# A change to a kernel

A Trainium2 kernel in Tile for eight cores. Each change is traced through the code before it is run; then its result is given, and at the end why.

## The inputs

From the reference program:

~~~python
kernel_name = 'mk_conv_preact_d2_conv_nchw256_r2_dc9fe8'
~~~

The reference program's inputs, by name, type and shape, before any split over the cores:

~~~text
x: bfloat16 [2, 128, 128, 128]
L0_conv_Wa: bfloat16 [128, 128]
L0_conv_ba: bfloat16 [128]
L0_conv_Wb: bfloat16 [128, 128]
L0_conv_bb: bfloat16 [128]
L0_conv_Wg: bfloat16 [128, 128]
L0_conv_bg: bfloat16 [128]
L0_conv_Wo: bfloat16 [128, 128]
L0_conv_bo: bfloat16 [128]
L1_conv_w_off: bfloat16 [18, 128, 3, 3]
L1_conv_b_off: bfloat16 [18]
L1_conv_w_def: bfloat16 [128, 128, 3, 3]
~~~

## The kernel

This version passes the check below.

~~~python
from concourse import bass, mybir
from concourse.kernels.custom_comms.operand import get_peer_info
from concourse.libnrt import ArmIdentity
from concourse.masks import make_identity
BF = mybir.dt.bfloat16
F32 = mybir.dt.float32
ACT = mybir.ActivationFunctionType
ALU = mybir.AluOpType
H = 128
W = 128
C = 128
CL = 16
RQ = 32
RS = RQ + 6
ZW = 138
NBX = 22
NB = 23
BYS = [(0, 3), (3, 8)]
GB = [(e - a) * NB - 1 for a, e in BYS]
GP = [(e - a) * NB + (e - a) * NB % 2 for a, e in BYS]
ZPB = NB + 1 + 128
NCLS = 24
WIN = 120
MTS = 153
RAD = 2
EPS = 1e-5
THRESH = 2.0
I32 = mybir.dt.int32
NARM = 128
PIECES = [(0, 2), (2, 4), (4, 5), (5, 6), (6, 7), (7, 8)]
PA = {ArmIdentity(k, n=NARM).logical: ArmIdentity(k, n=NARM).pa for k in range(NARM)}
def input_shard_spec():
    return {"x": (None, ("core_a", "core_b", "hbm"), None, None)}
def kernel(tc, ins, outs):
    nc = tc.nc
    x = ins["x"]
    out = outs[0]
    with (
        tc.sbuf_pool(name="const", bufs=1) as const,
        tc.sbuf_pool(name="keep", bufs=1) as keep,
        tc.psum_pool(name="psum", bufs=1) as psum,
    ):
        def ps_f(name):
            return psum.tile([128, 512], F32, name=name, tag="f", bufs=5)
        def ps_t(name):
            return psum.tile([128, 1024], BF, name=name, tag="t", bufs=3)
        stage0 = tc.sbuf_pool(name="stage0", bufs=1)
        s0 = stage0.__enter__()
        xin = s0.tile([128, 2, CL, W], BF, name="xin")
        for g in range(4):
            for b in range(2):
                nc.sync.dma_start(
                    out=xin[:, b, 4 * g:4 * g + 4, :],
                    in_=x[b, 4 * g:4 * g + 4, :, :].rearrange("c h w -> h c w"),
                )
        wts = const.tile([128, 4, 128], BF, name="wts")
        bias = const.tile([128, 3], BF, name="bias")
        bbc = const.tile([128, 128], BF, name="bbc")
        boff = const.tile([1, 18], BF, name="boff")
        w18 = s0.tile([18, C, 9], BF, name="w18")
        wdn = s0.tile([128, C, 9], BF, name="wdn")
        for i, n in enumerate(["Wa", "Wg", "Wb"]):
            nc.scalar.dma_start(out=wts[:, i, :], in_=ins["L0_conv_" + n][:, :])
        for i, n in enumerate(["ba", "bg", "bo"]):
            nc.scalar.dma_start(out=bias[:, i:i + 1], in_=ins["L0_conv_" + n][:].unsqueeze(1))
        nc.scalar.dma_start(out=bbc[:], in_=ins["L0_conv_bb"][:].partition_broadcast(128))
        nc.scalar.dma_start(out=wts[:, 3, :], in_=ins["L0_conv_Wo"][:, :])
        nc.sync.dma_start(out=w18[:], in_=ins["L1_conv_w_off"][:, :, :, :].rearrange("j c a b -> j c (a b)"))
        nc.sync.dma_start(out=boff[:], in_=ins["L1_conv_b_off"][:].unsqueeze(0))
        nc.sync.dma_start(out=wdn[:], in_=ins["L1_conv_w_def"][:, :, :, :].rearrange("o c a b -> o c (a b)"))
        ident = const.tile([128, 128], BF, name="ident")
        make_identity(nc, ident[:])
        ones = const.tile([128, 128], F32, name="ones")
        nc.vector.memset(ones[:], 1.0 / 128.0)
        warm = const.tile([128, 1], BF, name="warm")
        nc.vector.memset(warm[:], 0.0)
        nc.scalar.activation(warm[:], warm[:], ACT.Sigmoid)
        mts = [keep.tile([128, NCLS * MTS + 8], BF, name="mt%d" % i) for i in range(3)]
        nc.vector.memset(mts[0][:], 0.0)
        e0 = const.tile([128, 128], BF, name="e0")
        nc.vector.memset(e0[:], 0.0)
        nc.vector.memset(e0[0:1, :], 1.0)
        z = keep.tile([128, 40, ZW], BF, name="z")
        zp = [keep.tile([128, 24, ZPB], BF, name="zp%d" % i) for i in range(2)]
        x1c = keep.tile([128, RQ, W], BF, name="x1c")
        osb = x1c
        x1t = keep.tile([128, 3 + 2 * H + 3, CL], BF, name="x1t")
        far = const.tile([128, 2], F32, name="far")
        nc.gpsimd.memset(far[:], 0.0)
        fars = const.tile([128, 8, 2], F32, name="fars")
        dcol = const.tile([128, 5], F32, name="dcol")
        mhalf = const.tile([128, 8], F32, name="mhalf")
        nc.gpsimd.memset(mhalf[:], -0.5)
        for d in range(5):
            nc.gpsimd.memset(dcol[:, d:d + 1], float(RAD - d))
        nc.gpsimd.memset(x1t[:, 0:3, :], 0.0)
        nc.gpsimd.memset(x1t[:, 259:262, :], 0.0)
        zd = tc.dram_tile([RS, ZW, C], BF, name="zd")
        zero = s0.tile([RS, 7 * C], BF, name="zero")
        nc.gpsimd.memset(zero[:], 0.0)
        nc.gpsimd.dma_start(out=zd[:, 0:3, :].rearrange("r w c -> r (w c)"), in_=zero[:, 0:3 * C])
        nc.gpsimd.dma_start(out=zd[:, 131:ZW, :].rearrange("r w c -> r (w c)"), in_=zero[:])
        recv = s0.tile([128, 8, RS * CL], BF, name="recv")
        ssend = const.tile([128, 8, 6, 4], F32, name="ssend")
        srecv = const.tile([128, 8, 24], F32, name="srecv")
        for S in range(8):
            b, q = S // 4, S % 4
            nc.gpsimd.memset(ssend[:, S, 2, :], -1.0e30 if q == 0 else 0.0)
            nc.gpsimd.memset(ssend[:, S, 3, :], -1.0e30 if q == 3 else 0.0)
            nc.gpsimd.memset(ssend[:, S, 4, :], float(b))
            nc.gpsimd.memset(ssend[:, S, 5, :], float(RQ * q))
        emask = const.tile([128, 32], F32, name="emask")
        nc.gpsimd.tensor_copy(emask[:], ident[:, 0:32])
        expand = const.tile([128, 32, 4], F32, name="expand")
        nc.gpsimd.tensor_copy(expand[:], ident[:, 0:32].unsqueeze(2).to_broadcast([128, 32, 4]))
        stat1 = const.tile([128, 8, 2], F32, name="stat1")
        stat2 = const.tile([128, 8, 2], F32, name="stat2")
        sc1 = const.tile([128, 2, 8], F32, name="sc1")
        sc2 = const.tile([128, 2, 8], F32, name="sc2")
        with tc.sbuf_pool(name="l0", bufs=2) as l0:
            gms = {}
            def comb_a(mv, u0, n):
                me, va = mv[:, u0:u0 + n, 0], mv[:, u0:u0 + n, 1]
                sq = l0.tile([128, 8], F32, name="sq")
                nc.gpsimd.tensor_tensor(sq[:, 0:n], me, me, op=ALU.mult)
                nc.gpsimd.tensor_tensor(va, sq[:, 0:n], va, op=ALU.add)
                ps = ps_t("pst")[:].bitcast(F32)
                nc.tensor.matmul(ps[:, 0:2 * n], lhsT=ones[:], rhs=mv[:, u0:u0 + n, :].rearrange("p n s -> p (n s)"), start=True, stop=True)
                gms[0] = ps
            def comb_b(u0, n, sc, negmean):
                gm = l0.tile([128, 16], F32, name="gm")
                nc.scalar.activation(gm[:, 0:2 * n], gms[0][:, 0:2 * n], ACT.Copy)
                gv = gm[:, 0:2 * n].rearrange("p (n s) -> p n s", s=2)
                sq = l0.tile([128, 8], F32, name="sq")
                nm = l0.tile([128, 8], F32, name="nm")
                nc.gpsimd.tensor_tensor(sq[:, 0:n], gv[:, :, 0], gv[:, :, 0], op=ALU.mult)
                nc.gpsimd.tensor_tensor(sq[:, 0:n], gv[:, :, 1], sq[:, 0:n], op=ALU.subtract)
                nc.gpsimd.tensor_scalar(sq[:, 0:n], sq[:, 0:n], 0.0, EPS, op0=ALU.max, op1=ALU.add)
                ins = nc.gpsimd.tensor_tensor(sc[:, 0, u0:u0 + n], sq[:, 0:n], mhalf[:, 0:n], op=ALU.pow)
                dst = sc[:, 1, u0:u0 + n] if negmean else nm[:, 0:n]
                nc.gpsimd.tensor_scalar(dst, gv[:, :, 0], -1.0, None, op0=ALU.mult)
                if not negmean:
                    nc.gpsimd.tensor_tensor(sc[:, 1, u0:u0 + n], dst, sc[:, 0, u0:u0 + n], op=ALU.mult)
                return ins
            def xu(u):
                return xin[:, u % 2, 4 * (u // 2):4 * (u // 2) + 4, :]
            def stats1(u):
                bs = l0.tile([128, 6], F32, name="bs")
                nc.vector.bn_stats(bs[:], xu(u).rearrange("p c w -> p (c w)"))
                nc.vector.bn_aggr(stat1[:, u, :], bs[:])
            live = {}
            def stage_a(u):
                ptr = ps_t("ptr")
                for j in range(4):
                    nc.tensor.transpose(ptr[:, j * 128:(j + 1) * 128], xu(u)[:, j, :], ident[:])
                pT = l0.tile([128, 512], BF, name="pT")
                nc.vector.tensor_scalar(pT[:], ptr[:, 0:512], sc1[:, 0, u:u + 1], sc1[:, 1, u:u + 1], op0=ALU.mult, op1=ALU.add)
                live[u] = [pT]
            def stage_b(u):
                pT, = live[u]
                pa = ps_f("pa")
                nc.tensor.matmul(pa[:], lhsT=wts[:, 0, :], rhs=pT[:], start=True, stop=True)
                pb = ps_f("pb")
                for j in range(4):
                    nc.tensor.matmul(pb[:, j * 128:(j + 1) * 128], lhsT=pT[:, j * 128:(j + 1) * 128], rhs=wts[:, 2, :], start=True, stop=True)
                pg = ps_f("pg")
                nc.tensor.matmul(pg[:], lhsT=wts[:, 1, :], rhs=pT[:], start=True, stop=True)
                aT = l0.tile([128, 512], BF, name="aT")
                nc.scalar.activation(aT[:], pa[:], ACT.Identity, bias=bias[:, 0:1])
                bm = l0.tile([128, 4, 128], BF, name="bm")
                pbv = pb[:].rearrange("p (c l) -> p c l", c=4)
                if u % 2:
                    nc.scalar.activation(bm[:], pbv, ACT.Copy)
                else:
                    nc.vector.tensor_tensor(bm[:], pbv, bbc[:].unsqueeze(1).to_broadcast([128, 4, 128]), op=ALU.add)
                gT = l0.tile([128, 512], BF, name="gT")
                nc.scalar.activation(gT[:], pg[:], ACT.Sigmoid, bias=bias[:, 1:2])
                live[u] = [aT, bm, gT]
            def stage_c(u):
                aT, bm, gT = live[u]
                pab = ps_f("pab")
                if u % 2:
                    nc.tensor.matmul(pab[:], lhsT=bbc[:], rhs=aT[:], start=True, stop=False)
                for j in range(4):
                    nc.tensor.matmul(pab[:, j * 128:(j + 1) * 128], lhsT=bm[:, j, :], rhs=aT[:, j * 128:(j + 1) * 128], start=(u % 2 == 0), stop=(j == 3 or u % 2 == 0))
                m = l0.tile([128, 512], BF, name="m")
                nc.vector.tensor_tensor(m[:], pab[:], gT[:], op=ALU.mult)
                live[u] = [m]
            def stage_d(u):
                m, = live.pop(u)
                b, g = u % 2, u // 2
                po = ps_f("po")
                nc.tensor.matmul(po[:], lhsT=wts[:, 3, :], rhs=m[:], start=True, stop=False)
                for j in range(4):
                    nc.tensor.matmul(po[:, j * 128:(j + 1) * 128], lhsT=xu(u)[:, j, :], rhs=ident[:], start=False, stop=(j == 3))
                nc.scalar.activation(
                    x1t[:, 3 + 128 * b:131 + 128 * b, 4 * g:4 * g + 4].rearrange("p h c -> p c h"),
                    po[:].rearrange("p (c h) -> p c h", c=4), ACT.Identity, bias=bias[:, 2:3])
                bs2 = l0.tile([128, 6], F32, name="bs2")
                nc.vector.bn_stats(bs2[:], po[:])
                nc.vector.bn_aggr(stat2[:, u, :], bs2[:])
                nc.gpsimd.tensor_tensor(stat2[:, u, 0:1], stat2[:, u, 0:1], bias[:, 2:3], op=ALU.add)
            def fill(u0, u1):
                g0, g1 = u0 // 2, u1 // 2
                for b in range(2):
                    nc.gpsimd.tensor_copy(
                        ssend[:, 4 * b:4 * b + 4, 0:2, g0:g1],
                        sc2[:].rearrange("p s (g b) -> p b s g", b=2)[:, b, :, g0:g1].unsqueeze(1).to_broadcast([128, 4, 2, g1 - g0]))
            stats1(0)
            comb_a(stat1, 0, 1)
            stats1(1)
            comb_b(0, 1, sc1, False)
            stats1(2)
            for t in range(11):
                if t >= 2 and t - 2 < 8:
                    stage_c(t - 2)
                if t < 8:
                    stage_a(t)
                if t == 0:
                    stats1(3)
                    comb_a(stat1, 1, 3)
                    stats1(4)
                    comb_b(1, 3, sc1, False)
                    stats1(5)
                if 1 <= t < 9:
                    stage_b(t - 1)
                if t == 1:
                    stats1(6)
                    stats1(7)
                    comb_a(stat1, 4, 4)
                if t >= 3:
                    stage_d(t - 3)
                if t == 2:
                    with tc.issue_after(comb_b(4, 4, sc1, False).ins):
                        nc.gpsimd.memset(mts[1][:], 0.0)
                        nc.gpsimd.memset(mts[2][:], 0.0)
                if t == 7:
                    comb_a(stat2, 0, 4)
                    comb_b(0, 4, sc2, True)
                    fill(0, 4)
                if t == 10:
                    comb_a(stat2, 4, 4)
                    comb_b(4, 4, sc2, True)
            with tc.collective(replica_groups=[list(range(8))], shared_outs=[recv[:], srecv[:]], sems=2) as cc:
                xs = x1t[:, 0:38, :]
                src = bass.AP(tensor=xs.tensor, offset=xs.offset, ap=[list(xs.ap[0]), [32 * CL, 8], [1, RS * CL]])
                inc0 = cc.remote_dma_broadcast_einops(recv[:], src, remote_sem=cc.sems[0], rearrange="R p S f -> S p R f")
                fill(4, 8)
                inc1 = cc.remote_dma_broadcast_einops(
                    srecv[:], ssend[:].rearrange("p r h c -> p r (h c)"), remote_sem=cc.sems[1], rearrange="R p S f -> S p R f")
                woff0 = l0.tile([128, 9, 18], BF, name="woff0", bufs=1)
                pt = ps_t("pw")
                for k in range(9):
                    nc.tensor.transpose(pt[:, k * 18:(k + 1) * 18], w18[:, :, 8 - k], ident[0:18, 0:18])
                nc.scalar.activation(woff0[:].rearrange("c k j -> c (k j)"), pt[:, 0:162], ACT.Copy)
                wd0 = l0.tile([128, 9, 128], BF, name="wd0", bufs=1)
                for h in range(2):
                    pt = ps_t("pw")
                    n = 5 if h == 0 else 4
                    for k in range(n):
                        nc.tensor.transpose(pt[:, k * 128:(k + 1) * 128], wdn[:, :, h * 5 + k], ident[:])
                    nc.scalar.activation(wd0[:, h * 5:h * 5 + n, :].rearrange("c k o -> c (k o)"), pt[:, 0:n * 128], ACT.Copy)
                brow = const.tile([128, NCLS, 18], BF, name="brow")
                nc.gpsimd.memset(brow[:], 0.0)
                nc.gpsimd.memset(z[:, :, 0:3], 0.0)
                nc.gpsimd.memset(z[:, :, 131:ZW], 0.0)
                nc.gpsimd.memset(z[:, RS:40, 3:131], 0.0)
                for G in range(2):
                    nc.gpsimd.memset(zp[G][:, :, (BYS[G][1] - BYS[G][0] + 1) * NB:ZPB], 0.0)
                    nc.gpsimd.memset(zp[G][:, 0:12, 0:NB], 0.0)
                cc.wait_inc(cc.sems[0], inc0, acquire=[recv[:]])
                cc.wait_inc(cc.sems[1], inc1, acquire=[srecv[:]])
            seq = tc.manual_schedule()
            seq.__enter__()
            nc.gpsimd.tensor_copy(brow[0:1, :, :], boff[:].unsqueeze(1).to_broadcast([1, NCLS, 18]))
            rowt = s0.tile([128, RS, C], BF, name="rowt")
            ztok = s0.tile([128, RS, C], BF, name="ztok")
            rv = recv[:].rearrange("p s (h c) -> p h s c", c=CL)
            groups = [(0, 8), (8, 16), (16, 24), (24, 32), (32, RS)]
            pzs = []
            for h0, h1 in groups:
                if h0 == 16:
                    sv = srecv[:].rearrange("p s (r g) -> p r s g", g=4)
                    sm = const.tile([128, 4, 8, 4], F32, name="sm")
                    nc.vector.tensor_tensor(
                        sm[:], sv[:, 0:4, :, :], emask[:].rearrange("p (s g) -> p s g", g=4).unsqueeze(1).to_broadcast([128, 4, 8, 4]), op=ALU.mult)
                    sr = const.tile([128, 4], F32, name="sr")
                    nc.vector.tensor_reduce(sr[:], sm[:].rearrange("p r s g -> p r (s g)"), axis=mybir.AxisListType.X, op=ALU.add)
                    pst = ps_t("pst2")[:].bitcast(F32)
                    nc.tensor.matmul(pst[:, 0:4], lhsT=expand[:].rearrange("p s j -> p (s j)"), rhs=sr[:], start=True, stop=True)
                    cst = const.tile([128, 4], F32, name="cst")
                    nc.vector.tensor_copy(cst[:], pst[:, 0:4])
                    nc.vector.tensor_scalar(cst[:, 2:4], cst[:, 2:4], cst[:, 1:2], None, op0=ALU.add)
                rdst = rowt[:, h0:h1, :].rearrange("p h (s c) -> p h s c", s=8)
                if h0 >= 24:
                    nc.scalar.activation(rdst, rv[:, h0:h1, :, :], ACT.Copy)
                else:
                    nc.vector.tensor_copy(rdst, rv[:, h0:h1, :, :])
                pz = ps_f("pz")[:].bitcast(BF)
                for r in range(h0, h1):
                    nc.tensor.transpose(pz[:, (r - h0) * 128:(r - h0 + 1) * 128], rowt[:, r, :], ident[:])
                pzs.append(pz[:, 0:(h1 - h0) * 128].rearrange("p (r w) -> p r w", w=128))
            nm3 = s0.tile([128, 3, 8, 4, 4], BF, name="nm3")
            for r in range(3):
                nmv = sv[:, 1, :, :].unsqueeze(3).to_broadcast([128, 8, 4, 4])
                if r == 0:
                    nc.gpsimd.tensor_copy(nm3[:, 0, :, :, :], nmv)
                else:
                    nc.gpsimd.tensor_tensor(
                        nm3[:, r, :, :, :], nmv, sv[:, 1 + r, :, :].unsqueeze(3).to_broadcast([128, 8, 4, 4]), op=ALU.add)
            nmv = nm3[:].rearrange("p r s g j -> p r (s g j)")
            def zrows(gi, eng):
                r0, r1 = groups[gi]
                for a, e, col in ((r0, min(r1, 3), 2), (max(r0, 3), min(r1, 35), 1), (max(r0, 35), r1, 3)):
                    if a >= e:
                        continue
                    dst, src = z[:, a:e, 3:131], pzs[gi][:, a - r0:e - r0, :]
                    if eng == "a":
                        nc.scalar.activation(dst, src, ACT.Relu, bias=cst[:, col:col + 1])
                    else:
                        nc.vector.tensor_scalar(dst, src, cst[:, col:col + 1], 0.0, op0=ALU.add, op1=ALU.max)
            def resid(gi, eng):
                r0, r1 = groups[gi]
                a, e = max(r0, 3), min(r1, 35)
                dst, src = x1c[:, a - 3:e - 3, :], pzs[gi][:, a - r0:e - r0, :]
                if eng == "a":
                    nc.scalar.activation(dst, src, ACT.Copy)
                else:
                    nc.vector.tensor_copy(dst, src)
            def tokens(r0, r1, eng):
                for a, e, row in ((r0, min(r1, 3), 1), (max(r0, 3), min(r1, 35), 0), (max(r0, 35), r1, 2)):
                    if a < e:
                        nc.vector.tensor_tensor(
                            ztok[:, a:e, :], rowt[:, a:e, :], nmv[:, row, :].unsqueeze(1).to_broadcast([128, e - a, C]), op=ALU.add)
                if eng == "a":
                    nc.scalar.activation(ztok[:, r0:r1, :], ztok[:, r0:r1, :], ACT.Relu)
                else:
                    nc.vector.tensor_scalar(ztok[:, r0:r1, :], ztok[:, r0:r1, :], 0.0, None, op0=ALU.max)
                nc.sync.dma_start(out=zd[r0:r1, 3:131, :].rearrange("r w c -> w r c"), in_=ztok[:, r0:r1, :])
            zt = z[:, 0:1, 0:1]
            def zview(row, ap):
                return bass.AP(tensor=zt.tensor, offset=zt.offset + row, ap=[list(zt.ap[0])] + ap)
            def phase_copy(G, yph, eng):
                b0, b1 = BYS[G][0] + (yph < 2), BYS[G][1] + 1
                n = b1 - b0
                j0 = (b0 - BYS[G][0]) * NB
                dst = zp[G][:, yph * 6:yph * 6 + 6, j0:j0 + n * NB].rearrange("p x (y j) -> p x y j", j=NB)
                src = zview((4 * b0 + yph) * ZW, [[1, 6], [4 * ZW, n], [6, NB]])
                if eng == "a":
                    nc.scalar.activation(dst, src, ACT.Copy)
                elif eng == "v":
                    nc.vector.tensor_copy(dst, src)
                else:
                    nc.gpsimd.tensor_copy(dst, src)
            woff = const.tile([128, 9, 18], BF, name="woff")
            wd = const.tile([128, 9, 128], BF, name="wd")
            zrows(0, "v")
            zrows(1, "a")
            zrows(2, "v")
            nc.vector.tensor_scalar(woff[:], woff0[:], cst[:, 0:1], None, op0=ALU.mult)
            for yph, eng in ((2, "a"), (3, "v"), (0, "a"), (1, "v")):
                phase_copy(0, yph, eng)
            zrows(3, "a")
            zrows(4, "v")
            for yph in (2, 3, 0, 1):
                phase_copy(1, yph, "g")
            tokens(0, 14, "v")
            resid(0, "a")
            resid(1, "a")
            tokens(14, RS, "v")
            nc.gpsimd.tensor_scalar(wd[:], wd0[:], cst[:, 0:1], None, op0=ALU.mult)
            for gi in range(2, 5):
                resid(gi, "a")
        stage0.__exit__(None, None, None)
        with tc.sbuf_pool(name="l1", bufs=2, reuse_waits="tile") as l1:
            msb = [l1.tile([WIN, 216, GP[i]], BF, name="msb%d" % i, bufs=1) for i in range(2)]
            hats = [None, None]
            pos = [None, None]
            def offsets(G):
                po = ps_f("poff")
                pos[G] = po
                nc.tensor.matmul(po[:, 0:432], lhsT=e0[:], rhs=brow[:].rearrange("p c j -> p (c j)"), start=True, stop=False)
                pv = po[:, 0:432].rearrange("p (y x j) -> p y x j", y=4, x=6)
                for ry in range(-1, 5):
                    for rx in range(-1, 7):
                        y0, y1 = max(ry - 1, 0), min(ry + 1, 3) + 1
                        x0, x1 = max(rx - 1, 0), min(rx + 1, 5) + 1
                        wv = woff[:].rearrange("c (a b) j -> c a b j", a=3)[:, y0 - ry + 1:y1 - ry + 1, x0 - rx + 1:x1 - rx + 1, :]
                        sy, sx = 3 + ry, 3 + rx
                        st = (sy // 4) * NB + sx // 6
                        lhs = zp[G][:, (sy % 4) * 6 + sx % 6, st:st + 128]
                        nc.tensor.matmul(pv[:, y0:y1, x0:x1, :], lhsT=lhs, rhs=wv, start=False, stop=(ry == 4 and rx == 6))
            tts = {}
            def make_hat(G, d):
                if d == 0:
                    tts[G] = l1.tile([128, 5, 432], F32, name="tt", tag="S")
                    hats[G] = l1.tile([128, 5, NCLS, 9, 2], BF, name="hat")
                tt = tts[G]
                hv = hats[G][:].rearrange("p d c k a -> p d (c k a)")
                nc.scalar.activation(tt[:, d, :], pos[G][:, 0:432], ACT.Abs, bias=dcol[:, d:d + 1])
                nc.vector.tensor_scalar(hv[:, d, :], tt[:, d, :], 1.0, -1.0, op0=ALU.min, op1=ALU.add)
            def far_max(G):
                nc.vector.tensor_reduce(far[0:GB[G], G:G + 1], tts[G][0:GB[G], RAD, :], axis=mybir.AxisListType.X, op=ALU.max)
            def products(G, k, eng):
                hat = hats[G]
                mt = mts[k % 3]
                gb = GB[G]
                hv = hat[0:gb, :, :, k, :].rearrange("p d c a -> p c d a")
                hy = hv[:, :, :, 0:1].to_broadcast([gb, NCLS, 5, 5])
                hx = hv[:, :, :, 1].unsqueeze(2).to_broadcast([gb, NCLS, 5, 5])
                d0 = mt[0:gb, 26:27]
                o = bass.AP(tensor=d0.tensor, offset=d0.offset, ap=[list(d0.ap[0]), [MTS, NCLS], [12, 5], [1, 5]])
                eng.tensor_tensor(o, hy, hx, op=ALU.mult)
            def mt_group(G, k, h, eng):
                ky, kx = k // 3, k % 3
                off = (2 - ky) * 12 + 2 - kx
                mt = mts[k % 3]
                gb, gp = GB[G], GP[G]
                ptr = ps_t("pm")
                for i in range(8):
                    c = 8 * h + i
                    st = 26 + c * MTS - ((c // 6 + 2) * 12 + c % 6 + 2) + off
                    nc.tensor.transpose(ptr[:, i * gp:i * gp + gb], mt[:, st:st + 128], ident[:, 0:gb])
                c0 = k * NCLS + 8 * h
                dst = msb[G][:, c0:c0 + 8, 0:gb]
                src = ptr[0:WIN, 0:8 * gp].rearrange("p (c b) -> p c b", c=8)[:, :, 0:gb]
                if eng == "a":
                    nc.scalar.activation(dst, src, ACT.Copy)
                else:
                    nc.vector.tensor_copy(dst, src)
            xws = {}
            def window(by):
                xw = l1.tile([WIN, NBX, 128], BF, name="xw", bufs=5)
                for r in range(10):
                    zs = zd[4 * by + r:4 * by + r + 1, 0:12, :]
                    src = bass.AP(tensor=zs.tensor, offset=zs.offset, ap=[[C, 12], [6 * C, NBX], [1, C]])
                    nc.sync.dma_start(out=xw[12 * r:12 * r + 12, :, :], in_=src)
                xws[by] = xw
            Ss = {}
            def samp(by, bx, eng):
                G = 0 if by < BYS[0][1] else 1
                byl = by - BYS[G][0]
                if bx == 0:
                    Ss[by] = l1.tile([128, 36, 132], BF, name="S", tag="S")
                sp = ps_f("sp")
                for i in range(2):
                    nc.tensor.matmul(sp[:, i * 216:(i + 1) * 216], lhsT=xws[by][:, bx + i, :],
                                     rhs=msb[G][:, :, byl * NB + bx + i], start=True, stop=True)
                src = sp[:, 0:432].rearrange("p (i m x) -> p m i x", i=2, x=6)
                dst = Ss[by][:, :, 6 * bx:6 * bx + 12].rearrange("p m (i x) -> p m i x", i=2)
                if eng == "a":
                    nc.scalar.activation(dst, src, ACT.Copy)
                else:
                    nc.vector.tensor_copy(dst, src)
            def wdef(by):
                pw = ps_f("pwd")
                for k in range(9):
                    nc.tensor.matmul(pw[:], lhsT=wd[:, k, :], rhs=Ss[by][:, 4 * k:4 * k + 4, 0:128], start=(k == 0), stop=(k == 8))
                nc.vector.tensor_tensor(
                    osb[:, 4 * by:4 * by + 4, :], pw[:].rearrange("p (y x) -> p y x", y=4), x1c[:, 4 * by:4 * by + 4, :], op=ALU.add)
            stg = [tc.dram_tile([8, 128, 4 * (p1 - p0) * W], BF, name="stg%d" % i) for i, (p0, p1) in enumerate(PIECES)]
            outv = out[:, :, :, :].rearrange("b o (q r) w -> b q o r w", q=4)
            with tc.collective(replica_groups=[list(range(8))], shared_outs=[s[:, :, :] for s in stg] + [fars[:]], sems=len(PIECES) + 1) as cc:
                def ship(i):
                    p0, p1 = PIECES[i]
                    r0, r1 = 4 * p0, 4 * p1
                    for arm in tc.SwitchCoreId(engines=[mybir.EngineType.Pool, mybir.EngineType.SP], n=NARM):
                        rank = arm.logical % 8
                        base = arm.logical - rank
                        src = osb[:, r0:r1, :].rearrange("p r w -> p (r w)")
                        if rank:
                            peer = get_peer_info(PA[arm.logical], PA[base])
                            cc.remote_dma(stg[i][rank, :, :], src, remote_sem=cc.sems[i], pid=peer.peer_pid,
                                          routing_id=peer.peer_routing_id, dma_engine_mask=peer.peer_dma_mask)
                        else:
                            if i == 0:
                                cc.wait_entry_barrier(synchronizes=[])
                            inc = sum(bin(get_peer_info(PA[base + r], PA[base]).peer_dma_mask).count("1") for r in range(1, 8))
                            cc.wait_inc(cc.sems[i], inc, acquire=[stg[i][:, :, :]])
                            nc.sync.dma_start(out=outv[0, 0, :, r0:r1, :].rearrange("o r w -> o (r w)"), in_=src)
                            nc.sync.dma_start(out=outv[0, 1:4, :, r0:r1, :].rearrange("q o r w -> q o (r w)"), in_=stg[i][1:4, :, :])
                            nc.sync.dma_start(out=outv[1, :, :, r0:r1, :].rearrange("q o r w -> q o (r w)"), in_=stg[i][4:8, :, :])
                for by in range(5):
                    window(by)
                offsets(0)
                for d in range(5):
                    make_hat(0, d)
                for k in range(3):
                    products(0, k, nc.gpsimd if k % 2 else nc.vector)
                offsets(1)
                for k in range(9):
                    for h in range(3):
                        mt_group(0, k, h, "v" if (3 * k + h) % 2 else "a")
                    if k + 3 < 9:
                        products(0, k + 3, nc.gpsimd if k % 2 == 0 else nc.vector)
                    if k == 3:
                        far_max(0)
                    if 4 <= k:
                        make_hat(1, k - 4)
                for k in range(3):
                    products(1, k, nc.vector if k == 0 else nc.gpsimd)
                fill = []
                for k in range(9):
                    fill += [lambda k=k, h=h: mt_group(1, k, h, "v") for h in range(3)]
                    if k + 3 < 9:
                        fill += [lambda k=k: products(1, k + 3, nc.gpsimd)]
                n = NBX // 2
                done = 0
                for by in range(9):
                    for i in range(n):
                        if by < 8:
                            samp(by, 2 * i, ("v" if i % 4 == 3 else "a") if by < 3 else ("va"[i % 2]))
                        want = min(len(fill), max(0, by * n + i - 3) * len(fill) // (3 * n - 6))
                        while done < want:
                            fill[done]()
                            done += 1
                        if i == 2 and by >= 1:
                            wdef(by - 1)
                            for j, (p0, p1) in enumerate(PIECES):
                                if p1 == by:
                                    ship(j)
                    if by < 3:
                        window(by + 5)
                    if by == 2:
                        far_max(1)
                        inc = cc.remote_dma_broadcast_einops(
                            fars[:], far[:], remote_sem=cc.sems[len(PIECES)], repeat="R p f -> S p R f")
                    if by == 5:
                        cc.wait_inc(cc.sems[len(PIECES)], inc, acquire=[fars[:]])
                        fm = const.tile([128, 2], F32, name="fm")
                        nc.vector.tensor_reduce(fm[:, 0:1], fars[:].rearrange("p r g -> p (r g)"), axis=mybir.AxisListType.X, op=ALU.max)
                        nc.vector.tensor_scalar(fm[:, 1:2], fm[:, 0:1], THRESH, None, op0=ALU.is_gt)
                    if by == 6:
                        pf = ps_f("pf")
                        nc.tensor.matmul(pf[:, 0:1], lhsT=ones[:], rhs=fm[:, 1:2], start=True, stop=True)
                        flag = const.tile([128, 1], I32, name="flag")
                        nc.vector.tensor_scalar(flag[:], pf[:, 0:1], 0.0, None, op0=ALU.is_gt)
                seq.__exit__(None, None, None)
        trip = nc.values_load(flag[0:1, 0:1], min_val=0, max_val=1)
        with tc.If(trip > 0):
            with tc.sbuf_pool(name="fb", bufs=1) as fb:
                xg = tc.dram_tile([8, 128, (6 + 2 * H) * CL], BF, name="xg")
                tok = tc.dram_tile([2 * H * W, C], BF, name="tok")
                og = tc.dram_tile([8, 128, RQ * W], BF, name="og")
                with tc.collective(replica_groups=[list(range(8))], shared_outs=[xg[:, :, :]], sems=1) as cc:
                    inc = cc.remote_dma_broadcast_einops(
                        xg[:, :, :], x1t[:].rearrange("p h c -> p (h c)"), remote_sem=cc.sems[0], repeat="R p f -> S R p f")
                    cc.wait_inc(cc.sems[0], inc, acquire=[xg[:, :, :]])
                nmf = fb.tile([128, 8, 4, 4], F32, name="nmf")
                nc.vector.tensor_copy(nmf[:], srecv[:].rearrange("p s (r g) -> p r s g", g=4)[:, 1, :, :].unsqueeze(3).to_broadcast([128, 8, 4, 4]))
                nmr = nmf[:].rearrange("p s g j -> p (s g j)")
                tokv = tok[:, :].rearrange("(r w) c -> w r c", w=W)
                for ch in range(16):
                    r0 = 16 * ch
                    t1 = fb.tile([128, 8, 16 * CL], BF, name="t1", bufs=2)
                    nc.sync.dma_start(out=t1[:], in_=xg[:, :, (3 + r0) * CL:(19 + r0) * CL].rearrange("r p f -> p r f"))
                    t2 = fb.tile([128, 16, C], BF, name="t2", bufs=2)
                    nc.vector.tensor_copy(t2[:].rearrange("p h (s c) -> p h s c", s=8), t1[:].rearrange("p s (h c) -> p h s c", c=CL))
                    t3 = fb.tile([128, 16, C], BF, name="t3", bufs=2)
                    nc.vector.tensor_tensor(t3[:], t2[:], nmr.unsqueeze(1).to_broadcast([128, 16, C]), op=ALU.add)
                    nc.vector.tensor_scalar(t3[:], t3[:], 0.0, None, op0=ALU.max)
                    nc.sync.dma_start(out=tokv[:, r0:r0 + 16, :], in_=t3[:])
                off = fb.tile([128, 2, RQ, 9], F32, name="off")
                for y in range(RQ):
                    po = ps_f("po2")
                    nc.tensor.matmul(po[:, 0:18], lhsT=e0[:], rhs=brow[:, 0, :], start=True, stop=False)
                    for k in range(9):
                        ky, kx = k // 3, k % 3
                        nc.tensor.matmul(po[:, 0:18], lhsT=z[:, 2 + y + ky, 2 + kx:130 + kx], rhs=woff[:, 8 - k, :], start=False, stop=(k == 8))
                    nc.vector.tensor_copy(off[:, :, y, :], po[:, 0:18].rearrange("p (k a) -> p a k", a=2))
                def flat(t):
                    return t[:].rearrange("p a y k -> p (a y k)")
                def ft(name, dt=F32):
                    return fb.tile([128, 2, RQ, 9], dt, name=name)
                bi, base = ft("bi", I32), ft("base")
                nc.gpsimd.iota(bi[:, 0, :, :].rearrange("p y (i j) -> p y i j", i=3), pattern=[[1, RQ], [1, 3], [0, 3]], base=-1, channel_multiplier=0)
                nc.gpsimd.iota(bi[:, 1, :, :].rearrange("p y (i j) -> p y i j", i=3), pattern=[[0, RQ], [0, 3], [1, 3]], base=-1, channel_multiplier=1)
                nc.vector.tensor_copy(flat(base), flat(bi))
                nc.vector.tensor_scalar(base[:, 0, :, :], base[:, 0, :, :], srecv[:, 0, 20:21], None, op0=ALU.add)
                pos, fl, gt, fr = ft("pos"), ft("fl"), ft("gt"), ft("fr")
                nc.vector.tensor_tensor(flat(pos), flat(off), flat(base), op=ALU.add)
                nc.vector.tensor_scalar(flat(pos), flat(pos), -200.0, 400.0, op0=ALU.max, op1=ALU.min)
                nc.vector.tensor_copy(flat(bi), flat(pos))
                nc.vector.tensor_copy(flat(fl), flat(bi))
                nc.vector.tensor_tensor(flat(gt), flat(fl), flat(pos), op=ALU.is_gt)
                nc.vector.tensor_tensor(flat(fl), flat(fl), flat(gt), op=ALU.subtract)
                nc.vector.tensor_tensor(flat(fr), flat(pos), flat(fl), op=ALU.subtract)
                wgt, idx, inr = [], [], []
                for c in range(2):
                    ic, wc, nr, v = ft("ic%d" % c), ft("wc%d" % c), ft("nr%d" % c), ft("v%d" % c)
                    nc.vector.tensor_scalar(flat(ic), flat(fl), float(c), None, op0=ALU.add)
                    if c:
                        nc.vector.tensor_copy(flat(wc), flat(fr))
                    else:
                        nc.vector.tensor_scalar(flat(wc), flat(fr), -1.0, 1.0, op0=ALU.mult, op1=ALU.add)
                    for lo_, hi_, src, dst in ((0.0, 127.0, ic, wc), (-float(RAD), float(RAD), None, nr)):
                        if src is None:
                            src = v
                            nc.vector.tensor_tensor(flat(v), flat(ic), flat(base), op=ALU.subtract)
                            nc.vector.tensor_scalar(flat(dst), flat(src), lo_, None, op0=ALU.is_ge)
                        else:
                            nc.vector.tensor_scalar(flat(gt), flat(src), lo_, None, op0=ALU.is_ge)
                            nc.vector.tensor_tensor(flat(dst), flat(dst), flat(gt), op=ALU.mult)
                        nc.vector.tensor_scalar(flat(gt), flat(src), hi_, None, op0=ALU.is_le)
                        nc.vector.tensor_tensor(flat(dst), flat(dst), flat(gt), op=ALU.mult)
                    nc.vector.tensor_scalar(flat(ic), flat(ic), 0.0, 127.0, op0=ALU.max, op1=ALU.min)
                    wgt.append(wc)
                    idx.append(ic)
                    inr.append(nr)
                cw = fb.tile([128, 4, RQ, 9], F32, name="cw")
                ci = fb.tile([128, 4, RQ, 9], I32, name="ci")
                cf = fb.tile([128, RQ, 9], F32, name="cf")
                bof = fb.tile([128, 1], F32, name="bof")
                nc.vector.tensor_scalar(bof[:], srecv[:, 0, 16:17], float(H * W), None, op0=ALU.mult)
                for cy in range(2):
                    for cx in range(2):
                        c = 2 * cy + cx
                        nc.vector.tensor_tensor(cf[:], inr[cy][:, 0, :, :], inr[cx][:, 1, :, :], op=ALU.mult)
                        nc.vector.tensor_scalar(cf[:], cf[:], -1.0, 1.0, op0=ALU.mult, op1=ALU.add)
                        nc.vector.tensor_tensor(cw[:, c, :, :], wgt[cy][:, 0, :, :], wgt[cx][:, 1, :, :], op=ALU.mult)
                        nc.vector.tensor_tensor(cw[:, c, :, :], cw[:, c, :, :], cf[:], op=ALU.mult)
                        nc.vector.scalar_tensor_tensor(cf[:], idx[cy][:, 0, :, :], float(W), idx[cx][:, 1, :, :], op0=ALU.mult, op1=ALU.add)
                        nc.vector.tensor_scalar(cf[:], cf[:], bof[:, 0:1], None, op0=ALU.add)
                        nc.vector.tensor_copy(ci[:, c, :, :], cf[:])
                for y in range(RQ):
                    acc = fb.tile([128, 9, C], F32, name="acc", bufs=2)
                    nc.vector.memset(acc[:], 0.0)
                    for k in range(9):
                        for c in range(4):
                            gat = fb.tile([128, C], BF, name="gat", bufs=4)
                            nc.gpsimd.indirect_dma_start(
                                out=gat[:], out_offset=None, in_=tok[:, :],
                                in_offset=bass.IndirectOffsetOnAxis(ap=ci[:, c, y, k:k + 1], axis=0))
                            nc.vector.scalar_tensor_tensor(acc[:, k, :], gat[:], cw[:, c, y, k:k + 1], acc[:, k, :], op0=ALU.mult, op1=ALU.add)
                    accb = fb.tile([128, 9, C], BF, name="accb", bufs=2)
                    nc.vector.tensor_copy(accb[:], acc[:])
                    accT = fb.tile([128, 9, W], BF, name="accT", bufs=2)
                    for k0, k1 in ((0, 8), (8, 9)):
                        pt = ps_t("pt2")
                        for k in range(k0, k1):
                            nc.tensor.transpose(pt[:, (k - k0) * 128:(k - k0 + 1) * 128], accb[:, k, :], ident[:])
                        nc.vector.tensor_copy(accT[:, k0:k1, :].rearrange("p k w -> p (k w)"), pt[:, 0:(k1 - k0) * 128])
                    pw = ps_f("pw2")
                    for k in range(9):
                        nc.tensor.matmul(pw[:, 0:W], lhsT=wd[:, k, :], rhs=accT[:, k, :], start=(k == 0), stop=(k == 8))
                    nc.vector.tensor_tensor(osb[:, y, :], pw[:, 0:W], osb[:, y, :], op=ALU.add)
                with tc.collective(replica_groups=[list(range(8))], shared_outs=[og[:, :, :]], sems=1) as cc:
                    inc = cc.remote_dma_broadcast_einops(
                        og[:, :, :], osb[:].rearrange("p r w -> p (r w)"), remote_sem=cc.sems[0], repeat="R p f -> S R p f")
                    cc.wait_inc(cc.sems[0], inc, acquire=[og[:, :, :]])
                for b in range(2):
                    nc.sync.dma_start(out=out[b, :, :, :].rearrange("o (q r) w -> q o (r w)", q=4), in_=og[4 * b:4 * b + 4, :, :])
~~~

## The check

Each version is built for the chip and then run in the instruction-level simulator with its race detector on. The run must end, and the outputs must be finite and agree with the reference within bounds. A version can fail by a data race, a semaphore race, a deadlock, NaN or inf, wrong values, a read of memory that it has not written, or a refusal by the build. The simulator fills memory that was never written with NaN and refuses most reads of bytes that still belong to an earlier tile. Tile gives a tile its slot at its first write; tiles of one tag take their slots in the order in which the code first writes them, while other ready work may be reordered; a deadlock over slots is found when the kernel is built.

## Change 1, to the kernel above

~~~diff
--- before.py
+++ after.py
@@ -27,6 +27,7 @@
 THRESH = 2.0
 I32 = mybir.dt.int32
 NARM = 128
+XS = 84
 PIECES = [(0, 2), (2, 4), (4, 5), (5, 6), (6, 7), (7, 8)]
 PA = {ArmIdentity(k, n=NARM).logical: ArmIdentity(k, n=NARM).pa for k in range(NARM)}
 def input_shard_spec():
@@ -452,12 +453,16 @@
                     nc.scalar.activation(dst, src, ACT.Copy)
                 else:
                     nc.vector.tensor_copy(dst, src)
-            def wdef(by):
-                pw = ps_f("pwd")
-                for k in range(9):
-                    nc.tensor.matmul(pw[:], lhsT=wd[:, k, :], rhs=Ss[by][:, 4 * k:4 * k + 4, 0:128], start=(k == 0), stop=(k == 8))
-                nc.vector.tensor_tensor(
-                    osb[:, 4 * by:4 * by + 4, :], pw[:].rearrange("p (y x) -> p y x", y=4), x1c[:, 4 * by:4 * by + 4, :], op=ALU.add)
+            pws = {}
+            def wdef(by, k, x0=0, x1=W):
+                if k == 0:
+                    pws[by, x0] = ps_f("pwd")
+                n = x1 - x0
+                pw = pws[by, x0][:, 0:4 * n]
+                nc.tensor.matmul(pw, lhsT=wd[:, k, :], rhs=Ss[by][:, 4 * k:4 * k + 4, x0:x1], start=(k == 0), stop=(k == 8))
+                if k == 8:
+                    o = osb[:, 4 * by:4 * by + 4, x0:x1]
+                    nc.vector.tensor_tensor(o, pw.rearrange("p (y x) -> p y x", y=4), x1c[:, 4 * by:4 * by + 4, x0:x1], op=ALU.add)
             stg = [tc.dram_tile([8, 128, 4 * (p1 - p0) * W], BF, name="stg%d" % i) for i, (p0, p1) in enumerate(PIECES)]
             outv = out[:, :, :, :].rearrange("b o (q r) w -> b q o r w", q=4)
             with tc.collective(replica_groups=[list(range(8))], shared_outs=[s[:, :, :] for s in stg] + [fars[:]], sems=len(PIECES) + 1) as cc:
@@ -506,23 +511,41 @@
                         fill += [lambda k=k: products(1, k + 3, nc.gpsimd)]
                 n = NBX // 2
                 done = 0
-                for by in range(9):
+                def ship_after(by):
+                    for j, (p0, p1) in enumerate(PIECES):
+                        if p1 == by + 1:
+                            ship(j)
+                for by in range(8):
                     for i in range(n):
-                        if by < 8:
-                            samp(by, 2 * i, ("v" if i % 4 == 3 else "a") if by < 3 else ("va"[i % 2]))
+                        samp(by, 2 * i, ("v" if i % 4 == 3 else "a") if by < 3 else ("va"[i % 2]))
+                        if by == 0 and i == 5:
+                            far_max(1)
                         want = min(len(fill), max(0, by * n + i - 3) * len(fill) // (3 * n - 6))
                         while done < want:
                             fill[done]()
                             done += 1
-                        if i == 2 and by >= 1:
-                            wdef(by - 1)
-                            for j, (p0, p1) in enumerate(PIECES):
-                                if p1 == by:
-                                    ship(j)
+                        if by == 7:
+                            for k in range(2 * i - 2, 2 * i):
+                                if 0 <= k < 9:
+                                    wdef(6, k)
+                            if i == 6:
+                                ship_after(6)
+                            if i == 9:
+                                for k in range(3):
+                                    wdef(7, k, 0, XS)
+                        elif by >= 1 and i >= 2:
+                            wdef(by - 1, i - 2)
+                    if by == 7:
+                        for k in range(3, 9):
+                            wdef(7, k, 0, XS)
+                        for k in range(9):
+                            wdef(7, k, XS, W)
+                        ship_after(7)
+                    elif by >= 1:
+                        ship_after(by - 1)
                     if by < 3:
                         window(by + 5)
                     if by == 2:
-                        far_max(1)
                         inc = cc.remote_dma_broadcast_einops(
                             fars[:], far[:], remote_sem=cc.sems[len(PIECES)], repeat="R p f -> S p R f")
                     if by == 5:
~~~

### Trace

1. The diff, hunk by hunk.
 - `XS = 84` is a new module constant.
 - `wdef(by)` becomes `wdef(by, k, x0, x1)`: one matmul per call, its PSUM tile (tag "f", 5 slots) kept in `pws[by, x0]`, and the add into `osb` at `k == 8`.
 - `ship_after(by)` ships the piece whose `p1 == by + 1`, and the outer loop drops from 9 to 8 trips.
 - `far_max(1)` moves from the end of `by == 2` to `by == 0, i == 5`. It reads `tts[1]` and writes `far`.
 - At `by` 1 to 6, `wdef(by - 1, i - 2)` is spread over `i`, with ships at the end of the trip.
 - At `by == 7`, `wdef(6, ...)` goes two taps per `i`, and `wdef(7, ...)` is split at column 84.

2. Are all nine taps issued once per row block? `n = NBX // 2` is 11, so `i` runs 0 to 10.
 - For `by = 1`, i=2 gives k=0, i=6 gives k=4, i=10 gives k=8. `by = 6` handles block 5 the same way.
 - At `by = 7`, `range(2 * i - 2, 2 * i)` gives at i=0 {-2,-1}, dropped; i=1 {0,1}; i=2 {2,3}; i=3 {4,5}; i=4 {6,7}; i=5 {8,9} with 9 dropped. Block 6 closes at i=5.
 - Block 7, columns 0:84: k 0 to 2 at i=9, then 3 to 8 after the loop. Columns 84:128: all nine after that.
 - Every group opens with `start=(k == 0)` and closes with `stop=(k == 8)`, so the counts agree.

3. Does the early start on block 7 read columns of `Ss[7]` not yet written? `samp(by, 2 * i)` writes `6 * bx : 6 * bx + 12`, that is `12i : 12i + 12`. At i=9 its samp comes first in the trip, so columns 0:120 are written, and the group needs 0:84, complete after i=6. The right group reads 84:128 after i=10 has filled 0:132. Blocks 0 to 6 are read one trip after all eleven samps. Every column read has an earlier writer.

4. Shapes. For the default range, `4 * n` is 512, the whole fp32 bank. For 0:84 it is 336 columns against an rhs of `[128, 4, 84]`. For 84:128 it is 176 against `[128, 4, 44]`. `rearrange("p (y x) -> p y x", y=4)` gives x of 128, 84 or 44, matching the `osb` and `x1c` slices. The VectorE add has one PSUM input and one SBUF input and writes bf16 to SBUF, which is legal. `osb` is `x1c`, read and written with an identical pattern; the column halves are disjoint.

5. Do interleaved matmuls damage the accumulation left open across trips? Between k=0 and k=8 of block 0, PE runs samps for i=3 to 10, each with `start=True`, plus transposes into tag "t". The Trainium skill's PSUM page says a `first_mm` matmul clears written bits over its own 2 KiB bank and the quadrants written, and only that bank. An "f" tile is 512 fp32, one bank; a "t" tile is 1024 bf16, also one bank; 5 + 3 = 8 banks, no two live tiles sharing. The two groups of block 7 have separate `ps_f` tiles. The open sum survives.

6. Can the held bank starve tag "f"? At `by = 1`, i=2, `pws[1 - 1, 0]` takes one of five slots and holds it until the add after i=10. In between, `sp` tiles for i=3 to 10 are requested, eight tiles.
 - Were slots handed out strictly in rotation, the fifth following tile, at i=7, would need the held one. Slots are instead taken from a free pool.
 - Each `sp` is released by its own copy, traced right after its matmuls, so four slots keep cycling without needing the held one.
 - At `by = 7`, `(7, 0)` is held from i=9; samp i=10 and `(7, 84)` need two more. At the end of `by = 6`, `pf` is requested after block 5 has closed.
 No cycle follows from a free pool; this remains the point most dependent on allocation.

7. Tag "S" has two slots, in first-write order `tt` 0, `tt` 1, S0, S1, S2 and so on. S1 is first written at `by = 1`, i=0 and needs `tt` 1 released. Its readers are the min/add of `make_hat(1, ...)`, done before the samp loop, and `far_max(1)`, now at `by = 0`, i=5, before S1. S0 needs `tt` 0, last read by `far_max(0)` at k == 3. S2 at `by = 2` needs S0, whose last read is `wdef(0, 8)` at `by = 1`, i=10. S7 at `by = 7`, i=0 needs S5, last read at `by = 6`, i=10. Each release is traced ahead of its taker.

8. Is `tts[1][..., RAD, :]` complete at the new `far_max(1)`? `make_hat(1, k - 4)` runs for k=4 to 8, d=0 to 4, so slot `RAD` = 2 is written at k=6. `far` column 1 is written at `by = 0` and broadcast at `by == 2`; rows beyond `GB` keep the earlier memset. The value is the same as at the old place.

9. Ships. `ship_after(by - 1)` tests `p1 == by`: by=2 ships piece 0, by=4 piece 1, by=5 piece 2, by=6 piece 3. At `by = 7`, i=6 ships p1=7, after block 6 closed at i=5, and the end ships p1=8 after both halves of block 7. By=1 and by=3 ship nothing. All six go once, each after the adds into its rows.

10. Does the sequence of semaphore operations change? The old order was piece 0, `fars` broadcast at the end of `by == 2`, pieces 1 and 2, then the `fars` wait at the end of `by == 5`. The new code ships piece 0 before the `by == 2` broadcast and piece 2 before the `by == 5` wait. `wait_entry_barrier` still sits in the first ship. Pieces use `cc.sems[i]`, separate from `cc.sems[len(PIECES)]`. Past the entry barrier, peers send piece 0 without waiting on rank 0, so its wait ends, and the broadcasts follow on every core.

11. `window(7)` on the sync queue still follows ship 0 at `by == 2`; on rank 0 it waits on peers' sends. GpSimd `fill` work reaches `len(fill)` at `by = 2`, i=8, since (22 + 8 - 3) equals 3·11 - 6 = 27, so it now precedes ship 0's waits. `msb[1]` is full before `by = 3`.

12. Forecast. The riskiest new access is the accumulation bank held across eight samps. It is closed by bank-local `first_mm` clearing, by `if k == 8` ending the hold before the next block, and by free-pool slots. The partial-column read is closed by 84 = 12·7, below the 120 columns already written. No fault was met, so a pass is expected, with residual doubt over slot handling under the held bank.

Verdict before the run: it passes the check (chance of passing: 84 in 100).

### Result

The version passed the check.

## Why change 1 passed

A near version deadlocked:

~~~text
concourse.bass_interp.DeadlockException: Deadlock detected!
Tile S_1382 (needed by I-1386, InstActivation from kernel.py::453) is waiting for a slot of tag 'S' (without tag= or offset=, a tile's tag is its name) of pool 'l1' (bufs=2); all of that tag's slots are held by S_1264, tt_1128.
Tile sp_1443 (needed by I-1444, InstMatmult from kernel.py::448) is waiting for a slot of tag 'f' of pool 'psum' (bufs=5); all of that tag's slots are held by pwd_1426, sp_1383, sp_1397, sp_1421, sp_1428.
[cut]
~~~

From that version to this one:

~~~diff
--- before.py
+++ after.py
@@ -519,4 +519,6 @@
                     for i in range(n):
                         samp(by, 2 * i, ("v" if i % 4 == 3 else "a") if by < 3 else ("va"[i % 2]))
+                        if by == 0 and i == 5:
+                            far_max(1)
                         want = min(len(fill), max(0, by * n + i - 3) * len(fill) // (3 * n - 6))
                         while done < want:
@@ -545,5 +547,4 @@
                         window(by + 5)
                     if by == 2:
-                        far_max(1)
                         inc = cc.remote_dma_broadcast_einops(
                             fars[:], far[:], remote_sem=cc.sems[len(PIECES)], repeat="R p f -> S p R f")
~~~

The easiest place to break is where the open `pwd` sum meets the two slots of tag `S`. `wdef(by - 1, i - 2)` holds one of five `f` slots from i=2 until `if k == 8` at i=10. Meanwhile each `sp` slot is freed only by a copy into `Ss[by]`, which needs an `S` slot.

In the near version `far_max(1)`, last reader of `tts[1]`, stood after the `by == 2` loop. At `by = 1` the slots were held by `S_1264` and `tt_1128` (likely S0 and the second `tt`), so `S_1382`, likely S1, had none. The first copy therefore stalled. Tiles `sp_1383`, `sp_1397`, `sp_1421`, `sp_1428` with `pwd_1426` filled tag `f`, and `sp_1443` (likely i=4) could not start. The taps that would free S0 came behind it.

`if by == 0 and i == 5: far_max(1)` frees that slot before S1 is first written, so the copies run. The message shows the slot cycle; that later taps cannot overtake the stuck matmul is inferred from `tc.manual_schedule()`.

The starting kernel also had the late `far_max(1)`. There `wdef(by - 1)` issued all nine taps at i=2, with likely three `sp` tiles and one `pwd` held, so S0 was freed inside five slots.

On a chip. No chip run of this version is shown, and a pass in the simulator leaves that open.

The trace in hindsight. Step 7 decided it: S1 "needs `tt` 1 released", and `far_max(1)` stands before it. Step 6 lets each `sp` be "released by its own copy" without saying that this copy needs the `S` slot of step 7; that coupling is what the near version broke. Step 12 credits bank-local clearing, `if k == 8` and free-pool slots, and omits the moved `far_max(1)`. Step 10 errs in "so its wait ends, and the broadcasts follow on every core": `cc.wait_inc` here only declares the expected count and holds no engine; this core's later accesses to `stg[i]` wait, and the `fars` broadcast does not stand behind that call. Step 11's "ship 0's waits" holds for the entry barrier's wait, not for this call. The forecast does not turn on either. The result settles step 6's doubt about the held bank at build and in the simulator.

To carry over. When an accumulation is spread over a loop and so holds a PSUM slot longer, follow each neighbouring tile's release through its copy to the SBUF slot that copy needs. Check that the last reader of that slot's previous tile is issued before the loop can fill the PSUM tag.
